# A change to a kernel

A Trainium2 kernel in raw Bass. Each change is traced through the code before it is run; then its result is given, and at the end why.

## The inputs

From the reference program:

~~~python
kernel_name = 'mk_seq_postln_d1_jaxref_r8_cc7ee3'
~~~

The reference program's inputs, by name, type and shape:

~~~text
L0_attn_x: float32 [4, 1024, 128]
L0_attn_Wq: float32 [128, 128]
L0_attn_bq: float32 [128]
L0_attn_Wk: float32 [128, 128]
L0_attn_bk: float32 [128]
L0_attn_Wv: float32 [128, 128]
L0_attn_bv: float32 [128]
L0_attn_Wo: float32 [128, 128]
L0_attn_bo: float32 [128]
L0_attn_phase_modulators: float32 [16, 16]
L0_attn_interference_weights: float32 [16]
L0_ffn_router_w: float32 [128, 9]
L0_ffn_router_b: float32 [9]
L0_ffn_w1: float32 [8, 128, 512]
L0_ffn_w2: float32 [8, 512, 128]
~~~

## The kernel

This version passes the check below. Parts that the changes do not touch are left out, as marked.

~~~python
from contextlib import ExitStack
import numpy as np
import concourse.bass as bass
from concourse import mybir
FP32 = mybir.dt.float32
I32 = mybir.dt.int32
ALU = mybir.AluOpType
ACT = mybir.ActivationFunctionType
AX = mybir.AxisListType
P = 128
B, S, E = 4, 1024, 128
H, D, W = 16, 8, 16
NE, F, NR = 8, 512, 9
KT = S // P
HALF = 512
NH = B * H
VC = 32
G = 4
QG = S // G
NCH = 2 * W
CK = KT // 2
SLOTS = 4
GT = 4
NG = B * S // (GT * P)
FC = F // P
SCALE = 1.0 / np.sqrt(D)
KERR = 2.7e-18 * 1000000.0
EPS = 1e-5
SAFE_SCORE = 9000.0
SAFE_PRODUCT = SAFE_SCORE / (SCALE * D)
MAGIC = 1.5 * 2.0 ** 23
TWO_PI = (6.28125, 0.0019352436065673828, 6.357301884918343e-08)
PI = 3.1415925
RSQRT_SEED = float(0x5F3759DF)
SP_FULLS, SP_FREES = KT + 2, KT + 1
def build(nc, x, wq, bq, wk, bk, wv, bv, wo, bo, pm, iw, rw, rb, w1, w2, out):
    qt_dram = nc.dram_tensor("qt_scratch", (B, P, S), FP32, kind="Internal").ap()
    kt_dram = nc.dram_tensor("kt_scratch", (B, P, S), FP32, kind="Internal").ap()
    v_dram = nc.dram_tensor("v_scratch", (B, P, KT, E), FP32, kind="Internal").ap()
    att_dram = nc.dram_tensor("att_scratch", (B * S // P, P, E), FP32, kind="Internal").ap()
    x_tiles = x.rearrange("b (t p) e -> (b t) p e", p=P)
    out_tiles = out.rearrange("b (t p) e -> (b t) p e", p=P)
    ctx = ExitStack()
    with ctx:
        def sb(name, shape, dt=FP32):
            return ctx.enter_context(nc.sbuf_tensor(name, shape, dt))
        def ps(name, shape):
            return ctx.enter_context(nc.psum_tensor(name, shape, FP32))
        def sem(name):
            return ctx.enter_context(nc.semaphore(name))
# ... lines 51 to 80 left out
        tr = ps("tr", [P, 2, HALF])
# ... lines 82 to 87 left out
        def apart(engine):
            engine.nop(nofuse=True)
        scale_step = sem("scale_step")
        sine_ready = sem("sine_ready")
        x_loaded = sem("x_loaded")
        xT_ready, xT_made = sem("xT_ready"), sem("xT_made")
        q_mm, k_mm, v_mm = sem("q_mm"), sem("k_mm"), sem("v_mm")
        q_made, k_made, v_made = sem("q_made"), sem("k_made"), sem("v_made")
        peak_made = sem("peak_made")
        qkv_stored = sem("qkv_stored")
        peak_rows, peak_step = sem("peak_rows"), sem("peak_step")
        xa = scores[:, 0, 0, :].rearrange("p (t e) -> p t e", e=E)
        xT = scores[:, 0, 1, :]
        CONST_DMAS = 12
        def sync_setup(sp):
            def everywhere(ap, n):
                return ap.rearrange("(o n) -> o n", o=1).to_broadcast([P, n])
            loads = [(wq_sb[:, :], wq), (wk_sb[:, :], wk), (wv_sb[:, :], wv), (wo_sb[:, :], wo),
                     (bq_sb[:, :], bq.rearrange("(p o) -> p o", o=1)),
                     (bk_sb[:, :], bk.rearrange("(p o) -> p o", o=1)),
                     (bv_sb[:, :], everywhere(bv, E)), (bo_sb[:, :], everywhere(bo, E)),
                     (rw_sb[:, :], rw), (rb_sb[:, :], everywhere(rb, NR)),
                     (pm_sb[:, :], everywhere(pm.rearrange("w h -> (w h)"), W * H)),
                     (wl_weight[:, :], everywhere(iw, W))]
            for dst, src in loads:
                sp.dma_start(dst, src).then_inc(consts_loaded, 16)
            with sp.Fori(0, B) as b:
                sp.wait_ge(xT_ready, b)
                sp.dma_start(xa, x_tiles[bass.ds(b * KT, KT)].rearrange("t p e -> p t e")).then_inc(x_loaded, 16)
                sp.wait_ge(q_made, b + 1)
                sp.dma_start(qt_dram[bass.ds(b, 1)].rearrange("o p s -> p (o s)"), qt[:, :]).then_inc(qkv_stored, 16)
                sp.wait_ge(k_made, b + 1)
                sp.dma_start(kt_dram[bass.ds(b, 1)].rearrange("o p s -> p (o s)"), kt_[:, :]).then_inc(qkv_stored, 16)
                sp.wait_ge(v_made, b + 1)
                sp.dma_start(v_dram[bass.ds(b, 1)].rearrange("o p t e -> p (o t) e"), vv[:, :, :]).then_inc(qkv_stored, 16)
        def pool_setup(pool):
            nc.gpsimd.memset(ident[:, :], 1.0)
            nc.gpsimd.memset(headmask[:, :], 1.0)
            for e in range(NR):
                nc.gpsimd.memset(rank[:, e:e + 1], float(NR - e))
            nc.gpsimd.memset(vh[:, :, :], 0.0).then_inc(mask_zeroed, 1)
            pool.wait_ge(mask_zeroed, 1)
            nc.gpsimd.memset(vh[:, :, D:D + 1], 1.0)
            nc.gpsimd.affine_select(out=ident[:, :], in_=ident[:, :], compare_op=ALU.is_equal, fill=0.0,
                                    base=0, pattern=[[-1, P]], channel_multiplier=1)
            nc.gpsimd.affine_select(out=headmask[:, :], in_=headmask[:, :], compare_op=ALU.is_ge, fill=0.0,
                                    base=0, pattern=[[-D, H]], channel_multiplier=1).then_inc(mask_zeroed, 1)
            pool.wait_ge(mask_zeroed, 2)
            nc.gpsimd.affine_select(out=headmask[:, :], in_=headmask[:, :], compare_op=ALU.is_ge, fill=0.0,
                                    base=D - 1, pattern=[[D, H]], channel_multiplier=-1).then_inc(consts_made, 1)
        def scalar_setup(act):
            act.wait_ge(scale_step, 5)
            nc.scalar.activation(trig[:, :], trig[:, :], ACT.Sin, scale=0.5).then_inc(sine_ready, 1)
            act.wait_ge(consts_loaded, 16 * CONST_DMAS)
            act.preload_act_table(ACT.Exp)
            with act.Fori(0, B) as b:
                act.wait_ge(q_mm, b + 1)
                act.wait_ge(qkv_stored, 48 * b)
                act.wait_ge(peak_made, b)
                nc.scalar.activation(qt[:, :], sc[:, 1, :], ACT.Identity, bias=bq_sb[:, 0:1]).then_inc(q_made, 1)
                act.wait_ge(k_mm, b + 1)
                nc.scalar.activation(kt_[:, :], sc[:, 0, :], ACT.Identity, bias=bk_sb[:, 0:1]).then_inc(k_made, 1)
        def tensor_setup(pe):
            pe.wait_ge(consts_made, 1)
            pe.wait_ge(consts_loaded, 16 * CONST_DMAS)
            with pe.Fori(0, B) as b:
                pe.wait_ge(x_loaded, 16 * (b + 1))
                pe.wait_ge(k_made, b)
                for t in range(KT):
                    last = nc.tensor.transpose(sc[:, 0, t * P:(t + 1) * P], xa[:, t, :], ident[:, :])
                last.then_inc(xT_ready, 1)
                pe.wait_ge(xT_made, b + 1)
                pe.wait_ge(q_made, b)
                for half in range(2):
                    cols = slice(half * HALF, (half + 1) * HALF)
                    last = nc.tensor.matmul(sc[:, 1, cols], wq_sb[:, :], xT[:, cols], start=True, stop=True)
                last.then_inc(q_mm, 1)
                for half in range(2):
                    cols = slice(half * HALF, (half + 1) * HALF)
                    last = nc.tensor.matmul(sc[:, 0, cols], wk_sb[:, :], xT[:, cols], start=True, stop=True)
                last.then_inc(k_mm, 1)
                pe.wait_ge(v_made, b)
                for t in range(KT):
                    last = nc.tensor.matmul(tr[:, t // 4, (t % 4) * P:(t % 4 + 1) * P], xT[:, t * P:(t + 1) * P],
                                            wv_sb[:, :], start=True, stop=True)
                last.then_inc(v_mm, 1)
            pe.wait_ge(peak_step, 1)
            for i in range(2):
                last = nc.tensor.matmul(pv[0:1, 0, i * P:(i + 1) * P], peak[:, i:i + 1], ident[:, :],
                                        start=True, stop=True)
            last.then_inc(peak_rows, 1)
        def vector_setup(dve):
# ... lines 180 to 191 left out
            nc.vector.tensor_tensor(pm_sb[:, :], trig[:, :], trig[:, :], ALU.mult).then_inc(scale_step, 1)
            dve.wait_ge(scale_step, 6)
            nc.vector.tensor_scalar(trig[:, :], pm_sb[:, :], -2.0, 1.0, ALU.mult, ALU.add).then_inc(scale_step, 1)
            dve.wait_ge(scale_step, 7)
            nc.vector.tensor_tensor(pm_sb[:, :], trig[:, :], trig[:, :], ALU.mult).then_inc(scale_step, 1)
            dve.wait_ge(scale_step, 8)
            nc.vector.tensor_scalar(scales[:, :], pm_sb[:, :], SCALE, None, ALU.mult).then_inc(scale_step, 1)
            with dve.Fori(0, B) as b:
                dve.wait_ge(xT_ready, b + 1)
                dve.wait_ge(v_mm, b)
                nc.vector.tensor_copy(xT, sc[:, 0, :]).then_inc(xT_made, 1)
                dve.wait_ge(v_mm, b + 1)
                dve.wait_ge(qkv_stored, 48 * b)
                nc.vector.tensor_tensor(vv[:, :, :], tr[:, :, :].rearrange("p a (t e) -> p (a t) e", e=E),
                                        bv_sb[:, :].rearrange("p (o e) -> p o e", o=1).to_broadcast([P, KT, E]),
                                        ALU.add).then_inc(v_made, 1)
                dve.wait_ge(q_made, b + 1)
                nc.vector.tensor_reduce(peak[:, bass.ds(b, 1)], qt[:, :], axis=AX.X, op=ALU.max,
                                        apply_absolute_value=True)
                dve.wait_ge(k_made, b + 1)
                nc.vector.tensor_reduce(peak[:, bass.ds(b + B, 1)], kt_[:, :], axis=AX.X, op=ALU.max,
                                        apply_absolute_value=True).then_inc(peak_made, 1)
            dve.wait_ge(peak_made, B)
            nc.vector.tensor_reduce(recip[:, 0, 0:2], peak[:, :].rearrange("p (i b) -> p i b", b=B), axis=AX.X, op=ALU.max).then_inc(peak_made, 1)
            dve.wait_ge(peak_made, B + 1)
            nc.vector.tensor_copy(peak[:, 0:2], recip[:, 0, 0:2]).then_inc(peak_step, 1)
            dve.wait_ge(peak_rows, 1)
            nc.vector.tensor_reduce(peak_row[:, :], pv[0:1, 0, 0:2 * P].rearrange("p (i q) -> p i q", q=P), axis=AX.X,
                                    op=ALU.max).then_inc(peak_step, 1)
            dve.wait_ge(peak_step, 2)
            nc.vector.tensor_tensor(product[:, :], peak_row[:, 0:1], peak_row[:, 1:2], ALU.mult).then_inc(peak_step, 1)
            dve.wait_ge(peak_step, 3)
            nc.vector.tensor_scalar(flag[:, :], product[:, :], SAFE_PRODUCT, None, ALU.is_lt).then_inc(flag_ready, 1)
        qk_loaded, v_loaded = sem("qk_loaded"), sem("v_loaded")
        att_made, att_stored = sem("att_made"), sem("att_stored")
        def load_qk(sp, b):
            sp.dma_start(qt[:, :], qt_dram[bass.ds(b, 1)].rearrange("o p s -> p (o s)")).then_inc(qk_loaded, 16)
            sp.dma_start(kt_[:, :], kt_dram[bass.ds(b, 1)].rearrange("o p s -> p (o s)")).then_inc(qk_loaded, 16)
        def load_v(sp, b):
            sp.dma_start(vv[:, :, :], v_dram[bass.ds(b, 1)].rearrange("o p t e -> p (o t) e")).then_inc(v_loaded, 16)
        def store_att(sp, b):
            for hb in range(2):
                dst = att_dram[bass.ds(b * KT, KT)].rearrange("(g two) p e -> two p g e", two=2)[hb]
                sp.dma_start(dst, att[:, hb * G:(hb + 1) * G, :]).then_inc(att_stored, 16)
        km_ready = sem("km_ready")
        sc_full = sem("sc_full")
        sc_free = sem("sc_free")
        colmax_ready = sem("colmax_ready")
        diff_ready = sem("diff_ready")
        probs_ready = sem("probs_ready")
        slot_free = sem("slot_free")
        vh_ready = sem("vh_ready")
        pv_read = sem("pv_read")
        tr_full, tr_read = sem("tr_full"), sem("tr_read")
        norm_step = sem("norm_step")
        def sync_main(sp):
            load_qk(sp, 0)
            load_v(sp, 0)
            with sp.Fori(1, B) as b:
                sp.wait_ge(sc_full, SP_FULLS * H * b)
                load_qk(sp, b)
                sp.wait_ge(vh_ready, H * b)
                load_v(sp, b)
                sp.wait_ge(att_made, H * b)
                store_att(sp, b - 1)
            sp.wait_ge(att_made, H * B)
            store_att(sp, B - 1)
        def pool_main(pool):
            pool.sem_inc(slot_free, SLOTS)
            with pool.Fori(0, NH) as n:
                pool.wait_ge(v_loaded, 16 * (n // H + 1))
                pool.wait_ge(slot_free, NCH * n + SLOTS)
                nc.gpsimd.tensor_copy(vh[:, :, 0:D], vv[:, :, bass.ds((n % H) * D, D)]).then_inc(vh_ready, 1)
        def scalar_main(act):
# ... lines 266 to 268 left out
            with act.Fori(0, NH) as n:
                with act.Fori(0, 4) as quad:
                    for i in range(8):
                        w, half = i // 2, i % 2
                        chunk = NCH * n + 8 * quad + i
                        if i < 2:
                            act.wait_ge(diff_ready, KT * n + CK * (half + 1))
                        if half == 0:
                            act.reg_load(scale, scale_bits[:, bass.ds((4 * quad + w) * H + n % H, 1)])
                        act.wait_ge(slot_free, chunk + 1)
                        apart(act)
                        nc.scalar.activation(ring[:, i % SLOTS, :],
                                             scores[:, bass.ds(n % 2, 1), half * CK:(half + 1) * CK, :].rearrange("p o k s -> p (o k s)"),
                                             ACT.Exp, scale=scale).then_inc(probs_ready, 1)
        def score_tile(pe, m, k, first=False):
            if k == 0:
# ... lines 285 to 287 left out
            elif k == 1:
                if not first:
                    pe.wait_ge(diff_ready, KT * m)
            else:
                pe.wait_ge(sc_free, SP_FREES * m + k - 1)
            for half in range(2):
# ... lines 294 to 296 left out
        def transpose_colmax(pe, m):
            pe.wait_ge(colmax_ready, m + 1)
            for t in range(KT):
                last = nc.tensor.transpose(sc[:, 0, t * P:(t + 1) * P], colmax[:, t * P:(t + 1) * P], ident[:, :])
            last.then_inc(sc_full, 1)
        def broadcast_rowmax(pe, m):
            pe.wait_ge(sc_free, SP_FREES * (m + 1))
            for t in range(KT):
                last = nc.tensor.matmul(sc[:, 1, t * P:(t + 1) * P], rowmax[:, t:t + 1].to_broadcast([P, P]),
                                        ident[:, :], start=True, stop=True)
            last.then_inc(sc_full, 1)
        def weigh_values(pe, n, w):
            bank, cols = (w // 2) % 2, slice((w % 2) * QG, (w % 2 + 1) * QG)
            if w == 0:
                pe.wait_ge(vh_ready, n + 1)
            for half in range(2):
                i = 2 * w + half
                pe.wait_ge(probs_ready, NCH * n + i + 1)
                for k in range(CK):
                    for g in range(G):
                        col = k * S + g * QG
                        last = nc.tensor.matmul(pv[g * VC:(g + 1) * VC, bank, cols], vh[:, half * CK + k, :],
                                                ring[:, i % SLOTS, col:col + QG],
                                                start=(half == 0 and k == 0), stop=(half == 1 and k == CK - 1))
                last.then_inc(slot_free, 1)
        def transpose_numer(pe, n, quad):
            pe.wait_ge(tr_read, 4 * n + quad)
            for pair in range(2):
                pe.wait_ge(pv_read, 8 * n + 2 * quad + pair + 1)
                for blk in range(4):
                    last = nc.tensor.transpose(tr[:, pair, blk * P:(blk + 1) * P],
                                               numer[:, pair, blk * P:(blk + 1) * P], ident[:, :])
            last.then_inc(tr_full, 1)
        def head_products(pe, n, nxt):
            for quad in range(4):
                if quad == 3 and nxt is not None:
                    transpose_colmax(pe, nxt)
                for wi in range(4):
                    if quad < 2 and nxt is not None:
                        score_tile(pe, nxt, 4 * quad + wi)
                    weigh_values(pe, n, 4 * quad + wi)
                    if quad == 3 and wi == 0 and nxt is not None:
                        broadcast_rowmax(pe, nxt)
                transpose_numer(pe, n, quad)
        def tensor_main(pe):
            pe.wait_ge(qk_loaded, 32)
# ... lines 343 to 349 left out
        def mask_keys(dve, m, first=False):
            if not first:
                dve.wait_ge(sc_full, SP_FULLS * m - 2)
            dve.wait_ge(qk_loaded, 32 * (m // H + 1) if not first else 32)
            nc.vector.tensor_scalar(km[:, :], kt_[:, :], headmask[:, bass.ds(m % H, 1)], None, ALU.mult).then_inc(km_ready, 1)
        def copy_scores(dve, m, k):
            dve.wait_ge(sc_full, SP_FULLS * m + k + 1)
            nc.vector.tensor_copy(scores[:, bass.ds(m % 2, 1), k, :].rearrange("p o s -> p (o s)"), sc[:, k % 2, :]).then_inc(sc_free, 1)
# ... lines 358 to 365 left out
        def row_max(dve, m):
            dve.wait_ge(sc_full, SP_FULLS * m + KT + 1)
            nc.vector.tensor_reduce(rowmax[:, :], sc[:, 0, :].rearrange("p (t k) -> p t k", k=P), axis=AX.X,
                                    op=ALU.max).then_inc(sc_free, 1)
        def subtract_max(dve, m, k):
            if k == 0:
                dve.wait_ge(sc_full, SP_FULLS * (m + 1))
            tile_ = scores[:, bass.ds(m % 2, 1), k, :].rearrange("p o s -> p (o s)")
            nc.vector.tensor_tensor(tile_, tile_, sc[:, 1, :], ALU.subtract).then_inc(diff_ready, 1)
        def copy_numer(dve, n, quad, pair):
            dve.wait_ge(slot_free, SLOTS + NCH * n + 8 * quad + 4 * (pair + 1))
            dve.wait_ge(tr_full, 4 * n + quad)
            nc.vector.tensor_copy(numer[:, pair, :], pv[:, pair, :]).then_inc(pv_read, 1)
        def normalise(dve, n, quad):
            dve.wait_ge(tr_full, 4 * n + quad + 1)
            blocks = tr[:, :, :].rearrange("p a (m c) -> p (a m) c", c=VC)
            nc.vector.reciprocal(recip[:, :, :].rearrange("p w t -> p (w t)"),
                                 blocks[:, :, D]).then_inc(norm_step, 1)
            dve.wait_ge(norm_step, 8 * n + 2 * quad + 1)
            nc.vector.tensor_tensor(coef[:, :, :], recip[:, :, :],
                                    wl_weight[:, 4 * quad:4 * quad + 4].rearrange("p (w o) -> p w o", o=1).to_broadcast([P, 4, 8]),
                                    ALU.mult).then_inc(norm_step, 1)
            dve.wait_ge(norm_step, 8 * n + 2 * quad + 2)
            nc.vector.tensor_tensor(parts[:, 4 * quad:4 * quad + 4, :, :].rearrange("p w t d -> p (w t) d"), blocks[:, :, 0:D],
                                    coef[:, :, :].rearrange("p w (t o) -> p (w t) o", o=1).to_broadcast([P, 32, D]),
                                    ALU.mult).then_inc(tr_read, 1)
        def sum_wavelengths(dve, n):
            dve.wait_ge(tr_read, 4 * (n + 1))
            dve.wait_ge(att_stored, 32 * (n // H))
            nc.vector.tensor_reduce(att[:, :, bass.ds((n % H) * D, D)], parts[:, :, :, :].rearrange("p w t d -> p t d w"),
                                    axis=AX.X, op=ALU.add).then_inc(att_made, 1)
        def vector_head(dve, n, nxt):
            if nxt is not None:
                mask_keys(dve, nxt)
                dve.wait_ge(probs_ready, NCH * n)
            for quad in range(4):
                for wi in range(4):
                    if nxt is not None:
                        if quad < 2:
                            copy_scores(dve, nxt, 4 * quad + wi)
                        elif quad == 2:
                            column_max(dve, nxt, wi)
                        elif wi == 0:
                            row_max(dve, nxt)
                        else:
                            for k in range(3 * (wi - 1), min(3 * wi, KT)):
                                subtract_max(dve, nxt, k)
                    if wi % 2 == 1:
                        copy_numer(dve, n, quad, wi // 2)
                normalise(dve, n, quad)
            sum_wavelengths(dve, n)
        def vector_main(dve):
# ... lines 418 to 427 left out
            vector_head(dve, NH - 1, None)
        gen_masked, gen_scores, gen_read = sem("gen_masked"), sem("gen_scores"), sem("gen_read")
        gen_step = sem("gen_step")
        gen_sine, gen_exp = sem("gen_sine"), sem("gen_exp")
        gen_angle, gen_shifted = sem("gen_angle"), sem("gen_shifted")
        gen_weighed = sem("gen_weighed")
        gen_tr, gen_tr_read, gen_pv = sem("gen_tr"), sem("gen_tr_read"), sem("gen_pv")
        g_raw, g_s, g_x, g_n, g_t, g_c = (scores[:, 0, i, :] for i in range(6))
        g_acc = scores[:, 0, 6, :]
        g_pT = scores[:, 0, 7, :]
        g_p = scores[:, 1, 0, :]
        g_max, g_neg, g_z, g_coef = (colmax[:, i:i + 1] for i in range(4))
        GEN_STEPS = 11
        def sync_general(sp):
            with sp.Fori(0, B) as b:
                sp.wait_ge(att_made, H * KT * b)
                load_qk(sp, b)
                load_v(sp, b)
                sp.wait_ge(att_made, H * KT * (b + 1))
                store_att(sp, b)
        def tensor_general(pe):
            with pe.Fori(0, NH) as n:
                with pe.Fori(0, KT) as t:
                    j = n * KT + t
                    pe.wait_ge(gen_masked, j + 1)
                    for half in range(2):
                        cols = slice(half * HALF, (half + 1) * HALF)
                        last = nc.tensor.matmul(sc[:, 0, cols], km[:, 0:P], kt_[:, cols], start=True, stop=True)
                    last.then_inc(gen_scores, 1)
                    pe.wait_ge(gen_weighed, 2 * W * (j + 1))
                    for k in range(KT):
                        last = nc.tensor.transpose(sc[:, 1, k * P:(k + 1) * P], g_acc[:, k * P:(k + 1) * P], ident[:, :])
                    last.then_inc(gen_tr, 1)
                    pe.wait_ge(gen_tr_read, j + 1)
                    for k in range(KT):
                        last = nc.tensor.matmul(pv[:, 0, 0:D], g_pT[:, k * P:(k + 1) * P],
                                                vv[:, k, bass.ds((n % H) * D, D)], start=(k == 0), stop=(k == KT - 1))
                    last.then_inc(gen_pv, 1)
# ... lines 466 to 470 left out
                    act.wait_ge(gen_shifted, j * W + w + 1)
                    nc.scalar.activation(g_p, g_t, ACT.Exp, bias=g_neg, accum_out=g_z).then_inc(gen_exp, 1)
        def vector_general(dve):
            with dve.Fori(0, NH) as n:
                with dve.Fori(0, KT) as t:
                    j = n * KT + t
                    dve.wait_ge(qk_loaded, 32 * (n // H + 1))
                    dve.wait_ge(v_loaded, 16 * (n // H + 1))
                    dve.wait_ge(gen_scores, j)
                    nc.vector.tensor_scalar(km[:, 0:P], qt[:, bass.ds(t * P, P)], headmask[:, bass.ds(n % H, 1)], None,
                                            ALU.mult).then_inc(gen_masked, 1)
                    dve.wait_ge(gen_scores, j + 1)
                    nc.vector.tensor_copy(g_raw, sc[:, 0, :])
                    dve.wait_ge(gen_tr, j)
                    nc.vector.memset(g_acc, 0.0).then_inc(gen_read, 1)
                    with dve.Fori(0, W) as w:
                        dve.wait_ge(gen_read, j + 1)
                        i = j * W + w
                        done = i * GEN_STEPS
                        nc.vector.tensor_scalar(g_s, g_raw, scales[:, bass.ds(w * H + n % H, 1)], None, ALU.mult).then_inc(gen_step, 1)
                        dve.wait_ge(gen_step, done + 1)
                        nc.vector.scalar_tensor_tensor(g_x, g_s, KERR, g_s, ALU.mult, ALU.mult).then_inc(gen_step, 1)
# ... lines 493 to 511 left out
                        dve.wait_ge(gen_exp, i + 1)
                        nc.vector.reciprocal(g_max, g_z).then_inc(gen_step, 1)
                        dve.wait_ge(gen_step, done + 11)
                        nc.vector.tensor_tensor(g_coef, g_max, wl_weight[:, bass.ds(w, 1)], ALU.mult).then_inc(gen_weighed, 1)
                        dve.wait_ge(gen_weighed, 2 * i + 1)
                        nc.vector.scalar_tensor_tensor(g_acc, g_p, g_coef, g_acc, ALU.mult, ALU.add).then_inc(gen_weighed, 1)
                        dve.wait_ge(gen_weighed, 2 * i + 2)
                        apart(dve)
                    dve.wait_ge(gen_tr, j + 1)
                    nc.vector.tensor_copy(g_pT, sc[:, 1, :]).then_inc(gen_tr_read, 1)
                    dve.wait_ge(gen_pv, j + 1)
                    dve.wait_ge(att_stored, 32 * (n // H))
                    nc.vector.tensor_copy(att[:, bass.ds((t % 2) * G + t // 2, 1), bass.ds((n % H) * D, D)].rearrange("p o d -> p (o d)"),
                                          pv[:, 0, 0:D]).then_inc(att_made, 1)
        weights = ring[:, :, :].rearrange("p s c -> p (s c)")
        w1_sb = weights[:, 0:NE * F].rearrange("p (e f) -> p e f", f=F)
        w2_sb = weights[:, NE * F:2 * NE * F].rearrange("p (e c d) -> p e c d", e=NE, d=E)
        pool_area = scores[:, :, :, :].rearrange("p a k s -> p (a k s)")
        def area(i, n=1):
            return pool_area[:, i * HALF:(i + n) * HALF]
        tiles = lambda a: a.rearrange("p (t e) -> p t e", e=E)
        xg, ag, aT, z, x1, x1T, z2, yo = (area(i) for i in range(8))
        hT = area(8, 2 * FC).rearrange("p (a c t) -> p a c t", a=2, t=HALF)
        stats = area(16)[:, 0:GT * 6].rearrange("p (t s) -> p t s", s=6)
        mv = area(17)[:, 0:GT * 2].rearrange("p (t s) -> p t s", s=2)
# ... lines 537 to 542 left out
        ff_attT, ff_attT_made = sem("ff_attT"), sem("ff_attT_made")
        ff_y, ff_x1, ff_x1T, ff_x1T_made = sem("ff_y"), sem("ff_x1"), sem("ff_x1T"), sem("ff_x1T_made")
        ff_logits, ff_logits_made, ff_exp = sem("ff_logits"), sem("ff_logits_made"), sem("ff_exp")
        ff_hidden, ff_gelu = sem("ff_hidden"), sem("ff_gelu")
        ff_expert, ff_added = sem("ff_expert"), sem("ff_added")
        ff_step = sem("ff_step")
        ff_out, ff_stored = sem("ff_out"), sem("ff_stored")
        def sync_ff(sp):
            sp.wait_ge(att_stored, 32 * B)
            sp.dma_start(w1_sb, w1.rearrange("e d f -> d e f")).then_inc(ff_weights, 16)
            sp.dma_start(w2_sb.rearrange("p e c d -> p (e c) d"), w2.rearrange("e (c p) d -> p (e c) d", p=P)).then_inc(ff_weights, 16)
            with sp.Fori(0, NG) as g:
                sp.wait_ge(ff_x1, g)
                sp.dma_start(tiles(xg), x_tiles[bass.ds(g * GT, GT)].rearrange("t p e -> p t e")).then_inc(ff_in, 16)
                sp.dma_start(tiles(ag), att_dram[bass.ds(g * GT, GT)].rearrange("t p e -> p t e")).then_inc(ff_in, 16)
                sp.wait_ge(ff_out, g + 1)
                sp.dma_start(out_tiles[bass.ds(g * GT, GT)].rearrange("t p e -> p t e"), tiles(yo)).then_inc(ff_stored, 16)
            sp.wait_ge(ff_stored, 16 * NG)
        def hidden(pe, g, e):
            for c in range(FC):
                i = e * FC + c
                if i < 4:
                    pe.wait_ge(ff_gelu, NE * FC * g)
                else:
                    pe.wait_ge(ff_gelu, NE * FC * g + i - 3)
                nc.tensor.matmul(sc[:, (i // 2) % 2, (i % 2) * HALF:(i % 2 + 1) * HALF], w1_sb[:, e, c * P:(c + 1) * P], x1T,
                                 start=True, stop=True).then_inc(ff_hidden, 1)
        def expert_out(pe, g, e):
            pe.wait_ge(ff_gelu, NE * FC * g + (e + 1) * FC)
            pe.wait_ge(ff_added, NE * g + e - 1 if e >= 1 else NE * g)
            for t in range(GT):
                for c in range(FC):
                    last = nc.tensor.matmul(tr[:, e % 2, t * P:(t + 1) * P], hT[:, e % 2, c, t * P:(t + 1) * P], w2_sb[:, e, c, :],
                                            start=(c == 0), stop=(c == FC - 1))
            last.then_inc(ff_expert, 1)
        def tensor_ff(pe):
            pe.wait_ge(ff_weights, 32)
            with pe.Fori(0, NG) as g:
                pe.wait_ge(ff_in, 32 * (g + 1))
                for t in range(GT):
                    last = nc.tensor.transpose(pv[:, 0, t * P:(t + 1) * P], tiles(ag)[:, t, :], ident[:, :])
                last.then_inc(ff_attT, 1)
                pe.wait_ge(ff_attT_made, g + 1)
                for t in range(GT):
                    last = nc.tensor.matmul(pv[:, 1, t * P:(t + 1) * P], aT[:, t * P:(t + 1) * P], wo_sb[:, :], start=True, stop=True)
                last.then_inc(ff_y, 1)
                pe.wait_ge(ff_x1, g + 1)
                for t in range(GT):
                    last = nc.tensor.transpose(pv[:, 0, t * P:(t + 1) * P], tiles(x1)[:, t, :], ident[:, :])
                last.then_inc(ff_x1T, 1)
                pe.wait_ge(ff_x1T_made, g + 1)
                for t in range(GT):
                    last = nc.tensor.matmul(pv[:, 1, t * NR:(t + 1) * NR], x1T[:, t * P:(t + 1) * P], rw_sb[:, :], start=True, stop=True)
                last.then_inc(ff_logits, 1)
                hidden(pe, g, 0)
                for e in range(NE):
                    if e + 1 < NE:
                        hidden(pe, g, e + 1)
                    expert_out(pe, g, e)
        def scalar_ff(act):
            with act.Fori(0, NG) as g:
                act.wait_ge(ff_logits_made, g + 1)
                nc.scalar.activation(ex, lg, ACT.Exp).then_inc(ff_exp, 1)
                for i in range(NE * FC):
                    act.wait_ge(ff_hidden, NE * FC * g + i + 1)
                    if i // FC >= 2 and i % FC == 0:
                        act.wait_ge(ff_expert, NE * g + i // FC - 1)
                    elif i % FC == 0:
                        act.wait_ge(ff_expert, NE * g)
                    nc.scalar.activation(hT[:, (i // FC) % 2, i % FC, :], sc[:, (i // 2) % 2, (i % 2) * HALF:(i % 2 + 1) * HALF],
                                         ACT.Gelu).then_inc(ff_gelu, 1)
        def vector_ff(dve):
            steps = [0]
            def body(g, total):
                def then(ins):
                    ins.then_inc(ff_step, 1)
                    steps[0] += 1
                    dve.wait_ge(ff_step, total * g + steps[0])
                def layer_norm(src, dst, signal):
                    for t in range(GT):
                        last = nc.vector.bn_stats(stats[:, t, :], tiles(src)[:, t, :])
                    then(last)
                    apart(dve)
                    for t in range(GT):
                        last = nc.vector.bn_aggr(mv[:, t, :], stats[:, t, :])
                    then(last)
                    then(nc.vector.tensor_scalar(var_, mv[:, :, 1], EPS, None, ALU.add))
                    then(nc.vector.tensor_scalar(y_.bitcast(I32), var_.bitcast(I32), -0.5, RSQRT_SEED, ALU.mult, ALU.add))
                    for _ in range(4):
                        then(nc.vector.tensor_tensor(t_, y_, y_, ALU.mult))
                        then(nc.vector.scalar_tensor_tensor(t_, t_, -0.5, var_, ALU.mult, ALU.mult))
                        then(nc.vector.scalar_tensor_tensor(y_, t_, 1.5, y_, ALU.add, ALU.mult))
                    for t in range(GT):
                        last = nc.vector.tensor_scalar(tiles(dst)[:, t, :], tiles(src)[:, t, :], mv[:, t, 0:1], y_[:, t:t + 1],
                                                       ALU.subtract, ALU.mult)
                    last.then_inc(signal, 1)
                def wide(a):
                    return a.rearrange("p (t o) -> p t o", o=1).to_broadcast([P, GT, NR])
                def pick(dst, src):
                    then(nc.vector.tensor_reduce(m4, src, axis=AX.X, op=ALU.max))
                    then(nc.vector.tensor_tensor(eq, src, wide(m4), ALU.is_equal))
                    then(nc.vector.tensor_tensor(eq, eq, rank[:, :].rearrange("p (o r) -> p o r", o=1).to_broadcast([P, GT, NR]), ALU.mult))
                    then(nc.vector.tensor_reduce(m4, eq, axis=AX.X, op=ALU.max))
                    then(nc.vector.tensor_tensor(dst, eq, wide(m4), ALU.is_equal))
# ... lines 647 to 651 left out
                then(nc.vector.tensor_tensor(z, z, pv[:, 1, :], ALU.add))
                layer_norm(z, x1, ff_x1)
                dve.wait_ge(ff_x1T, g + 1)
                nc.vector.tensor_copy(x1T, pv[:, 0, :]).then_inc(ff_x1T_made, 1)
# ... lines 656 to 666 left out
                pick(oh2, lg)
                then(nc.vector.tensor_tensor(oh, oh, oh2, ALU.add))
                then(nc.vector.tensor_tensor(gates, oh, pr, ALU.mult))
                for t in range(GT):
                    last = nc.vector.scalar_tensor_tensor(tiles(z2)[:, t, :], tiles(x1)[:, t, :], gates[:, t, NE:NE + 1],
                                                          tiles(x1)[:, t, :], ALU.mult, ALU.add)
                then(last)
                for e in range(NE):
                    dve.wait_ge(ff_expert, NE * g + e + 1)
                    if e:
                        dve.wait_ge(ff_added, NE * g + e)
                    for t in range(GT):
                        last = nc.vector.scalar_tensor_tensor(tiles(z2)[:, t, :], tr[:, e % 2, t * P:(t + 1) * P], gates[:, t, e:e + 1],
                                                              tiles(z2)[:, t, :], ALU.mult, ALU.add)
                    last.then_inc(ff_added, 1)
                dve.wait_ge(ff_added, NE * (g + 1))
                dve.wait_ge(ff_stored, 16 * g)
                layer_norm(z2, yo, ff_out)
                return steps[0]
            with dve.Fori(0, NG) as g:
                n = body(g, FF_STEPS)
                assert n == FF_STEPS, n
        FF_STEPS = 53
        @block.sync
        def _(sp):
            sync_setup(sp)
            sp.wait_ge(qkv_stored, 48 * B)
            sp.wait_ge(flag_ready, 1)
            safe = sp.value_load(flag[0:1, 0:1], min_val=0, max_val=1)
            with sp.If(safe == 1):
                sync_main(sp)
            with sp.Else():
                sync_general(sp)
            sync_ff(sp)
        @block.gpsimd
        def _(pool):
            pool_setup(pool)
            pool.wait_ge(flag_ready, 1)
            safe = pool.value_load(flag[0:1, 0:1], min_val=0, max_val=1)
            with pool.If(safe == 1):
                pool_main(pool)
            with pool.Else():
                pool.nop()
        @block.scalar
        def _(act):
            scalar_setup(act)
            act.wait_ge(flag_ready, 1)
            safe = act.value_load(flag[0:1, 0:1], min_val=0, max_val=1)
            with act.If(safe == 1):
                scalar_main(act)
            with act.Else():
                scalar_general(act)
            scalar_ff(act)
        @block.tensor
        def _(pe):
            tensor_setup(pe)
            pe.wait_ge(flag_ready, 1)
            safe = pe.value_load(flag[0:1, 0:1], min_val=0, max_val=1)
            with pe.If(safe == 1):
                tensor_main(pe)
            with pe.Else():
                tensor_general(pe)
            tensor_ff(pe)
        @block.vector
        def _(dve):
            vector_setup(dve)
            dve.wait_ge(flag_ready, 1)
            safe = dve.value_load(flag[0:1, 0:1], min_val=0, max_val=1)
            with dve.If(safe == 1):
                vector_main(dve)
            with dve.Else():
                vector_general(dve)
            vector_ff(dve)
_INS = ["L0_attn_x", "L0_attn_Wq", "L0_attn_bq", "L0_attn_Wk", "L0_attn_bk", "L0_attn_Wv", "L0_attn_bv",
        "L0_attn_Wo", "L0_attn_bo", "L0_attn_phase_modulators", "L0_attn_interference_weights",
        "L0_ffn_router_w", "L0_ffn_router_b", "L0_ffn_w1", "L0_ffn_w2"]
def kernel(**inputs):
# ... lines 744 to 747 left out
    for name in _INS:
        a = np.ascontiguousarray(inputs[name])
        arrays[f"in_{name}"] = a
        args.append(nc.dram_tensor(f"in_{name}", a.shape, mybir.dt.from_np(a.dtype), kind="ExternalInput").ap())
    args.append(nc.dram_tensor("out", (B, S, E), FP32, kind="ExternalOutput").ap())
# ... lines 753 to 756 left out
~~~

## The check

Each version is built for the chip and then run in the instruction-level simulator with its race detector on. The run must end, and the outputs must be finite and agree with the reference within bounds. A version can fail by a data race, a semaphore race, a deadlock, NaN or inf, wrong values, a read of memory that it has not written, or a refusal by the build. The simulator fills memory that was never written with NaN and refuses most reads of bytes that still belong to an earlier tile.

## Change 1, to the kernel above

~~~diff
--- before.py
+++ after.py
@@ -32,6 +32,7 @@
 TWO_PI = (6.28125, 0.0019352436065673828, 6.357301884918343e-08)
 PI = 3.1415925
 RSQRT_SEED = float(0x5F3759DF)
+START = 1
 SP_FULLS, SP_FREES = KT + 2, KT + 1
 def build(nc, x, wq, bq, wk, bk, wv, bv, wo, bo, pm, iw, rw, rb, w1, w2, out):
     qt_dram = nc.dram_tensor("qt_scratch", (B, P, S), FP32, kind="Internal").ap()
@@ -112,15 +113,19 @@
             for dst, src in loads:
                 sp.dma_start(dst, src).then_inc(consts_loaded, 16)
             with sp.Fori(0, B) as b:
-                sp.wait_ge(xT_ready, b)
+                sp.wait_ge(xT_ready, b + START)
                 sp.dma_start(xa, x_tiles[bass.ds(b * KT, KT)].rearrange("t p e -> p t e")).then_inc(x_loaded, 16)
-                sp.wait_ge(q_made, b + 1)
+                sp.wait_ge(q_made, b + 1 + START)
                 sp.dma_start(qt_dram[bass.ds(b, 1)].rearrange("o p s -> p (o s)"), qt[:, :]).then_inc(qkv_stored, 16)
-                sp.wait_ge(k_made, b + 1)
+                sp.wait_ge(k_made, b + 1 + START)
                 sp.dma_start(kt_dram[bass.ds(b, 1)].rearrange("o p s -> p (o s)"), kt_[:, :]).then_inc(qkv_stored, 16)
-                sp.wait_ge(v_made, b + 1)
+                sp.wait_ge(v_made, b + 1 + START)
                 sp.dma_start(v_dram[bass.ds(b, 1)].rearrange("o p t e -> p (o t) e"), vv[:, :, :]).then_inc(qkv_stored, 16)
         def pool_setup(pool):
+            for started in (xT_ready, q_made, k_made, v_mm, v_made, peak_made, qkv_stored, probs_ready, tr_full,
+                            tr_read, att_made, att_stored, gen_scores, gen_tr, ff_x1, ff_gelu, ff_expert,
+                            ff_added, ff_stored):
+                pool.sem_inc(started, START)
             nc.gpsimd.memset(ident[:, :], 1.0)
             nc.gpsimd.memset(headmask[:, :], 1.0)
             for e in range(NR):
@@ -142,8 +147,8 @@
             act.preload_act_table(ACT.Exp)
             with act.Fori(0, B) as b:
                 act.wait_ge(q_mm, b + 1)
-                act.wait_ge(qkv_stored, 48 * b)
-                act.wait_ge(peak_made, b)
+                act.wait_ge(qkv_stored, 48 * b + START)
+                act.wait_ge(peak_made, b + START)
                 nc.scalar.activation(qt[:, :], sc[:, 1, :], ACT.Identity, bias=bq_sb[:, 0:1]).then_inc(q_made, 1)
                 act.wait_ge(k_mm, b + 1)
                 nc.scalar.activation(kt_[:, :], sc[:, 0, :], ACT.Identity, bias=bk_sb[:, 0:1]).then_inc(k_made, 1)
@@ -152,12 +157,12 @@
             pe.wait_ge(consts_loaded, 16 * CONST_DMAS)
             with pe.Fori(0, B) as b:
                 pe.wait_ge(x_loaded, 16 * (b + 1))
-                pe.wait_ge(k_made, b)
+                pe.wait_ge(k_made, b + START)
                 for t in range(KT):
                     last = nc.tensor.transpose(sc[:, 0, t * P:(t + 1) * P], xa[:, t, :], ident[:, :])
                 last.then_inc(xT_ready, 1)
                 pe.wait_ge(xT_made, b + 1)
-                pe.wait_ge(q_made, b)
+                pe.wait_ge(q_made, b + START)
                 for half in range(2):
                     cols = slice(half * HALF, (half + 1) * HALF)
                     last = nc.tensor.matmul(sc[:, 1, cols], wq_sb[:, :], xT[:, cols], start=True, stop=True)
@@ -166,7 +171,7 @@
                     cols = slice(half * HALF, (half + 1) * HALF)
                     last = nc.tensor.matmul(sc[:, 0, cols], wk_sb[:, :], xT[:, cols], start=True, stop=True)
                 last.then_inc(k_mm, 1)
-                pe.wait_ge(v_made, b)
+                pe.wait_ge(v_made, b + START)
                 for t in range(KT):
                     last = nc.tensor.matmul(tr[:, t // 4, (t % 4) * P:(t % 4 + 1) * P], xT[:, t * P:(t + 1) * P],
                                             wv_sb[:, :], start=True, stop=True)
@@ -197,23 +202,23 @@
             dve.wait_ge(scale_step, 8)
             nc.vector.tensor_scalar(scales[:, :], pm_sb[:, :], SCALE, None, ALU.mult).then_inc(scale_step, 1)
             with dve.Fori(0, B) as b:
-                dve.wait_ge(xT_ready, b + 1)
-                dve.wait_ge(v_mm, b)
+                dve.wait_ge(xT_ready, b + 1 + START)
+                dve.wait_ge(v_mm, b + START)
                 nc.vector.tensor_copy(xT, sc[:, 0, :]).then_inc(xT_made, 1)
-                dve.wait_ge(v_mm, b + 1)
-                dve.wait_ge(qkv_stored, 48 * b)
+                dve.wait_ge(v_mm, b + 1 + START)
+                dve.wait_ge(qkv_stored, 48 * b + START)
                 nc.vector.tensor_tensor(vv[:, :, :], tr[:, :, :].rearrange("p a (t e) -> p (a t) e", e=E),
                                         bv_sb[:, :].rearrange("p (o e) -> p o e", o=1).to_broadcast([P, KT, E]),
                                         ALU.add).then_inc(v_made, 1)
-                dve.wait_ge(q_made, b + 1)
+                dve.wait_ge(q_made, b + 1 + START)
                 nc.vector.tensor_reduce(peak[:, bass.ds(b, 1)], qt[:, :], axis=AX.X, op=ALU.max,
                                         apply_absolute_value=True)
-                dve.wait_ge(k_made, b + 1)
+                dve.wait_ge(k_made, b + 1 + START)
                 nc.vector.tensor_reduce(peak[:, bass.ds(b + B, 1)], kt_[:, :], axis=AX.X, op=ALU.max,
                                         apply_absolute_value=True).then_inc(peak_made, 1)
-            dve.wait_ge(peak_made, B)
+            dve.wait_ge(peak_made, B + START)
             nc.vector.tensor_reduce(recip[:, 0, 0:2], peak[:, :].rearrange("p (i b) -> p i b", b=B), axis=AX.X, op=ALU.max).then_inc(peak_made, 1)
-            dve.wait_ge(peak_made, B + 1)
+            dve.wait_ge(peak_made, B + 1 + START)
             nc.vector.tensor_copy(peak[:, 0:2], recip[:, 0, 0:2]).then_inc(peak_step, 1)
             dve.wait_ge(peak_rows, 1)
             nc.vector.tensor_reduce(peak_row[:, :], pv[0:1, 0, 0:2 * P].rearrange("p (i q) -> p i q", q=P), axis=AX.X,
@@ -252,9 +257,9 @@
                 load_qk(sp, b)
                 sp.wait_ge(vh_ready, H * b)
                 load_v(sp, b)
-                sp.wait_ge(att_made, H * b)
+                sp.wait_ge(att_made, H * b + START)
                 store_att(sp, b - 1)
-            sp.wait_ge(att_made, H * B)
+            sp.wait_ge(att_made, H * B + START)
             store_att(sp, B - 1)
         def pool_main(pool):
             pool.sem_inc(slot_free, SLOTS)
@@ -311,7 +316,7 @@
                 pe.wait_ge(vh_ready, n + 1)
             for half in range(2):
                 i = 2 * w + half
-                pe.wait_ge(probs_ready, NCH * n + i + 1)
+                pe.wait_ge(probs_ready, NCH * n + i + 1 + START)
                 for k in range(CK):
                     for g in range(G):
                         col = k * S + g * QG
@@ -320,7 +325,7 @@
                                                 start=(half == 0 and k == 0), stop=(half == 1 and k == CK - 1))
                 last.then_inc(slot_free, 1)
         def transpose_numer(pe, n, quad):
-            pe.wait_ge(tr_read, 4 * n + quad)
+            pe.wait_ge(tr_read, 4 * n + quad + START)
             for pair in range(2):
                 pe.wait_ge(pv_read, 8 * n + 2 * quad + pair + 1)
                 for blk in range(4):
@@ -374,10 +379,10 @@
             nc.vector.tensor_tensor(tile_, tile_, sc[:, 1, :], ALU.subtract).then_inc(diff_ready, 1)
         def copy_numer(dve, n, quad, pair):
             dve.wait_ge(slot_free, SLOTS + NCH * n + 8 * quad + 4 * (pair + 1))
-            dve.wait_ge(tr_full, 4 * n + quad)
+            dve.wait_ge(tr_full, 4 * n + quad + START)
             nc.vector.tensor_copy(numer[:, pair, :], pv[:, pair, :]).then_inc(pv_read, 1)
         def normalise(dve, n, quad):
-            dve.wait_ge(tr_full, 4 * n + quad + 1)
+            dve.wait_ge(tr_full, 4 * n + quad + 1 + START)
             blocks = tr[:, :, :].rearrange("p a (m c) -> p (a m) c", c=VC)
             nc.vector.reciprocal(recip[:, :, :].rearrange("p w t -> p (w t)"),
                                  blocks[:, :, D]).then_inc(norm_step, 1)
@@ -390,14 +395,14 @@
                                     coef[:, :, :].rearrange("p w (t o) -> p (w t) o", o=1).to_broadcast([P, 32, D]),
                                     ALU.mult).then_inc(tr_read, 1)
         def sum_wavelengths(dve, n):
-            dve.wait_ge(tr_read, 4 * (n + 1))
-            dve.wait_ge(att_stored, 32 * (n // H))
+            dve.wait_ge(tr_read, 4 * (n + 1) + START)
+            dve.wait_ge(att_stored, 32 * (n // H) + START)
             nc.vector.tensor_reduce(att[:, :, bass.ds((n % H) * D, D)], parts[:, :, :, :].rearrange("p w t d -> p t d w"),
                                     axis=AX.X, op=ALU.add).then_inc(att_made, 1)
         def vector_head(dve, n, nxt):
             if nxt is not None:
                 mask_keys(dve, nxt)
-                dve.wait_ge(probs_ready, NCH * n)
+                dve.wait_ge(probs_ready, NCH * n + START)
             for quad in range(4):
                 for wi in range(4):
                     if nxt is not None:
@@ -440,10 +445,10 @@
         GEN_STEPS = 11
         def sync_general(sp):
             with sp.Fori(0, B) as b:
-                sp.wait_ge(att_made, H * KT * b)
+                sp.wait_ge(att_made, H * KT * b + START)
                 load_qk(sp, b)
                 load_v(sp, b)
-                sp.wait_ge(att_made, H * KT * (b + 1))
+                sp.wait_ge(att_made, H * KT * (b + 1) + START)
                 store_att(sp, b)
         def tensor_general(pe):
             with pe.Fori(0, NH) as n:
@@ -476,12 +481,12 @@
                     j = n * KT + t
                     dve.wait_ge(qk_loaded, 32 * (n // H + 1))
                     dve.wait_ge(v_loaded, 16 * (n // H + 1))
-                    dve.wait_ge(gen_scores, j)
+                    dve.wait_ge(gen_scores, j + START)
                     nc.vector.tensor_scalar(km[:, 0:P], qt[:, bass.ds(t * P, P)], headmask[:, bass.ds(n % H, 1)], None,
                                             ALU.mult).then_inc(gen_masked, 1)
-                    dve.wait_ge(gen_scores, j + 1)
+                    dve.wait_ge(gen_scores, j + 1 + START)
                     nc.vector.tensor_copy(g_raw, sc[:, 0, :])
-                    dve.wait_ge(gen_tr, j)
+                    dve.wait_ge(gen_tr, j + START)
                     nc.vector.memset(g_acc, 0.0).then_inc(gen_read, 1)
                     with dve.Fori(0, W) as w:
                         dve.wait_ge(gen_read, j + 1)
@@ -517,10 +522,10 @@
                         nc.vector.scalar_tensor_tensor(g_acc, g_p, g_coef, g_acc, ALU.mult, ALU.add).then_inc(gen_weighed, 1)
                         dve.wait_ge(gen_weighed, 2 * i + 2)
                         apart(dve)
-                    dve.wait_ge(gen_tr, j + 1)
+                    dve.wait_ge(gen_tr, j + 1 + START)
                     nc.vector.tensor_copy(g_pT, sc[:, 1, :]).then_inc(gen_tr_read, 1)
                     dve.wait_ge(gen_pv, j + 1)
-                    dve.wait_ge(att_stored, 32 * (n // H))
+                    dve.wait_ge(att_stored, 32 * (n // H) + START)
                     nc.vector.tensor_copy(att[:, bass.ds((t % 2) * G + t // 2, 1), bass.ds((n % H) * D, D)].rearrange("p o d -> p (o d)"),
                                           pv[:, 0, 0:D]).then_inc(att_made, 1)
         weights = ring[:, :, :].rearrange("p s c -> p (s c)")
@@ -548,28 +553,28 @@
         ff_step = sem("ff_step")
         ff_out, ff_stored = sem("ff_out"), sem("ff_stored")
         def sync_ff(sp):
-            sp.wait_ge(att_stored, 32 * B)
+            sp.wait_ge(att_stored, 32 * B + START)
             sp.dma_start(w1_sb, w1.rearrange("e d f -> d e f")).then_inc(ff_weights, 16)
             sp.dma_start(w2_sb.rearrange("p e c d -> p (e c) d"), w2.rearrange("e (c p) d -> p (e c) d", p=P)).then_inc(ff_weights, 16)
             with sp.Fori(0, NG) as g:
-                sp.wait_ge(ff_x1, g)
+                sp.wait_ge(ff_x1, g + START)
                 sp.dma_start(tiles(xg), x_tiles[bass.ds(g * GT, GT)].rearrange("t p e -> p t e")).then_inc(ff_in, 16)
                 sp.dma_start(tiles(ag), att_dram[bass.ds(g * GT, GT)].rearrange("t p e -> p t e")).then_inc(ff_in, 16)
                 sp.wait_ge(ff_out, g + 1)
                 sp.dma_start(out_tiles[bass.ds(g * GT, GT)].rearrange("t p e -> p t e"), tiles(yo)).then_inc(ff_stored, 16)
-            sp.wait_ge(ff_stored, 16 * NG)
+            sp.wait_ge(ff_stored, 16 * NG + START)
         def hidden(pe, g, e):
             for c in range(FC):
                 i = e * FC + c
                 if i < 4:
-                    pe.wait_ge(ff_gelu, NE * FC * g)
+                    pe.wait_ge(ff_gelu, NE * FC * g + START)
                 else:
-                    pe.wait_ge(ff_gelu, NE * FC * g + i - 3)
+                    pe.wait_ge(ff_gelu, NE * FC * g + i - 3 + START)
                 nc.tensor.matmul(sc[:, (i // 2) % 2, (i % 2) * HALF:(i % 2 + 1) * HALF], w1_sb[:, e, c * P:(c + 1) * P], x1T,
                                  start=True, stop=True).then_inc(ff_hidden, 1)
         def expert_out(pe, g, e):
-            pe.wait_ge(ff_gelu, NE * FC * g + (e + 1) * FC)
-            pe.wait_ge(ff_added, NE * g + e - 1 if e >= 1 else NE * g)
+            pe.wait_ge(ff_gelu, NE * FC * g + (e + 1) * FC + START)
+            pe.wait_ge(ff_added, (NE * g + e - 1 if e >= 1 else NE * g) + START)
             for t in range(GT):
                 for c in range(FC):
                     last = nc.tensor.matmul(tr[:, e % 2, t * P:(t + 1) * P], hT[:, e % 2, c, t * P:(t + 1) * P], w2_sb[:, e, c, :],
@@ -586,7 +591,7 @@
                 for t in range(GT):
                     last = nc.tensor.matmul(pv[:, 1, t * P:(t + 1) * P], aT[:, t * P:(t + 1) * P], wo_sb[:, :], start=True, stop=True)
                 last.then_inc(ff_y, 1)
-                pe.wait_ge(ff_x1, g + 1)
+                pe.wait_ge(ff_x1, g + 1 + START)
                 for t in range(GT):
                     last = nc.tensor.transpose(pv[:, 0, t * P:(t + 1) * P], tiles(x1)[:, t, :], ident[:, :])
                 last.then_inc(ff_x1T, 1)
@@ -606,9 +611,9 @@
                 for i in range(NE * FC):
                     act.wait_ge(ff_hidden, NE * FC * g + i + 1)
                     if i // FC >= 2 and i % FC == 0:
-                        act.wait_ge(ff_expert, NE * g + i // FC - 1)
+                        act.wait_ge(ff_expert, NE * g + i // FC - 1 + START)
                     elif i % FC == 0:
-                        act.wait_ge(ff_expert, NE * g)
+                        act.wait_ge(ff_expert, NE * g + START)
                     nc.scalar.activation(hT[:, (i // FC) % 2, i % FC, :], sc[:, (i // 2) % 2, (i % 2) * HALF:(i % 2 + 1) * HALF],
                                          ACT.Gelu).then_inc(ff_gelu, 1)
         def vector_ff(dve):
@@ -672,15 +677,15 @@
                                                           tiles(x1)[:, t, :], ALU.mult, ALU.add)
                 then(last)
                 for e in range(NE):
-                    dve.wait_ge(ff_expert, NE * g + e + 1)
+                    dve.wait_ge(ff_expert, NE * g + e + 1 + START)
                     if e:
-                        dve.wait_ge(ff_added, NE * g + e)
+                        dve.wait_ge(ff_added, NE * g + e + START)
                     for t in range(GT):
                         last = nc.vector.scalar_tensor_tensor(tiles(z2)[:, t, :], tr[:, e % 2, t * P:(t + 1) * P], gates[:, t, e:e + 1],
                                                               tiles(z2)[:, t, :], ALU.mult, ALU.add)
                     last.then_inc(ff_added, 1)
-                dve.wait_ge(ff_added, NE * (g + 1))
-                dve.wait_ge(ff_stored, 16 * g)
+                dve.wait_ge(ff_added, NE * (g + 1) + START)
+                dve.wait_ge(ff_stored, 16 * g + START)
                 layer_norm(z2, yo, ff_out)
                 return steps[0]
             with dve.Fori(0, NG) as g:
@@ -690,7 +695,7 @@
         @block.sync
         def _(sp):
             sync_setup(sp)
-            sp.wait_ge(qkv_stored, 48 * B)
+            sp.wait_ge(qkv_stored, 48 * B + START)
             sp.wait_ge(flag_ready, 1)
             safe = sp.value_load(flag[0:1, 0:1], min_val=0, max_val=1)
             with sp.If(safe == 1):
~~~

### Trace

**Step 1. The diff, hunk by hunk.**
- Constants: adds `START = 1`.
- `sync_setup`: `xT_ready`, `q_made`, `k_made`, `v_made` waits each grow by START.
- `pool_setup`: a loop of `pool.sem_inc(started, START)` over 19 semaphores, ahead of the first memset.
- `scalar_setup`: `qkv_stored`, `peak_made` waits.
- `tensor_setup`: `k_made`, `q_made`, `v_made` waits.
- `vector_setup`: `xT_ready`, `v_mm`, `qkv_stored`, `q_made`, `k_made`, `peak_made` waits.
- `sync_main`: two `att_made` waits.
- `weigh_values`, `transpose_numer`: `probs_ready`, `tr_read`.
- `copy_numer`, `normalise`, `sum_wavelengths`, `vector_head`: `tr_full`, `tr_read`, `att_stored`, `probs_ready`.
- General path: `att_made`, `gen_scores`, `gen_tr`, `att_stored`.
- Feed-forward: `att_stored`, `ff_x1`, `ff_stored`, `ff_gelu`, `ff_expert`, `ff_added`.
- Sync block: `qkv_stored` at 48*B + START.
No buffer, bank, shape or index changes.

**Step 2. Names.** `pool_setup` uses `probs_ready`, `ff_x1` and others that are bound further down in `build`. Its body runs only from `@block.gpsimd`, at the end of `build`, after `ff_out, ff_stored = sem("ff_out"), sem("ff_stored")`. All 19 names are bound by then, and START is a module global.

**Step 3. Is any wait on a raised semaphore left unshifted?** Each name is followed through the printed lines.
- `xT_ready`: SP and DVE, both shifted. `q_made`: SP, PE, DVE. `k_made`: the same three. `v_mm`: DVE twice. `v_made`: SP, PE. `peak_made`: ACT, then DVE at B and B + 1. `qkv_stored`: ACT, DVE, SP.
- `probs_ready`: `weigh_values`, `vector_head`. `tr_full`: two sites. `tr_read`: two. `att_made`: four. `att_stored`: three.
- `gen_scores`: two. `gen_tr`: two.
- `ff_x1`: SP, PE. `ff_gelu`: three. `ff_expert`: three. `ff_added`: three. `ff_stored`: two.
All carry START. In the reverse direction, no semaphore outside the list has a shifted wait: `x_loaded`, `xT_made`, `q_mm`, `k_mm`, `vh_ready`, `pv_read`, `slot_free`, `gen_pv` and `ff_out` keep their old numbers.

**Step 4. Hidden lines.** Parts of `body`, `column_max`, `kernel`, `scalar_general`, `scalar_main`, `score_tile`, `tensor_main`, `vector_ff`, `vector_general`, `vector_main` and `vector_setup` are left out, so a wait there on a raised name cannot be ruled out or asserted.

**Step 5. Can the first trip be met by the wrong increment?** At b = 0, SP waits `xT_ready` >= 1. The candidates are the pool's increment and PE's `last.then_inc(xT_ready, 1)`. PE's follows `pe.wait_ge(x_loaded, 16 * (b + 1))`, and that load is issued after SP's wait, so only the pool's can serve. DVE then waits for 2, which needs both. PE's second increment needs `x_loaded` = 32, which SP issues after `v_made` >= 2, itself raised by DVE after the wait for 2. The wait for 2 is therefore met by one fixed set.

**Step 6. The other setup counts.** PE at b = 0 waits `k_made` >= 1, `q_made` >= 1 and `v_made` >= 1. ACT's and DVE's increments of these follow PE's own `q_mm`, `k_mm`, `v_mm` of the same trip, so the pool's is the only one possible. DVE waits `v_mm` >= 1 before `xT_made`; PE raises `v_mm` only after `xT_made`. At b = 3, `q_made` waits are 4 (PE) and 5 (SP, DVE), against 1 + 3 and 1 + 4. `peak_made` ends at B + START = 5, then 6 after the first final reduce. These agree.

**Step 7. Is the pool's increment ordered before the real ones?** The 19 increments stand before the memsets on the pool's one instruction stream; `consts_made` comes from the last `affine_select`, after two `mask_zeroed` waits. PE begins with `pe.wait_ge(consts_made, 1)`. Every increment of a raised name by PE, and by ACT or DVE through `q_mm`, `v_mm` and the flag, follows this. SP's stores follow `q_made` >= 2. The chain reaches every producer.

**Step 8. Semaphores that DMAs also increment.** `qkv_stored`, `att_stored` and `ff_stored` now start at 1. The Trainium skill's page DMA: Bandwidth & Descriptors says to dedicate a DMA's semaphore, to have it at 0 at first DMA use and to wait for multiples of 16. This is a real departure from that advice. Does it break a count? At b = 1, ACT waits for 49 = 1 + 3 × 16. Only all sixteen parts of all three stores reach 49; with one part missing the value is 48. No later store can fill the gap: the q store of b = 1 needs `q_made` = 3, which ACT raises after its own wait for 49. The same page says that only the full 16 means the data has landed, and 49 demands exactly that for each.
At b = 0 the wait is for 1. DVE may reach it with the q store in flight, but the pool's 1 is already ordered earlier, and the wait protects nothing then, as 48 * 0 did.
`att_stored`: n = 8 waits for 33 = 1 + 2 × 16; SP's next stores require `att_made` of head 15, behind that wait. `sync_ff` waits for 129 = 1 + 4 × 32. `ff_stored` waits for 1 + 16g and at the end 16 * NG + 1, NG = 8, so 129. Whether a builder check refuses the mixture cannot be read here.

**Step 9. Main path trips.** n = 0, quad 0: `copy_numer` waits `tr_full` >= 1, given; PE's `transpose_numer` waits `tr_read` >= 1, given; `normalise` waits for 2, after PE's first. n = 63, quad 3: 4 × 63 + 3 + 2 = 257 = 1 + 256. `weigh_values` at the last chunk waits `probs_ready` = 32 × 63 + 31 + 2 = 2049 = 1 + 2048. `sync_main` waits `att_made` 9, 17, 25 and last 33 = 1 + H*B with H = 8 per batch as loop stride (H is 16 in the constants).

**Step 10. Correction.** H = 16, so the `att_made` waits are 17, 33, 49 and last 65, against 1 + 16 per batch; NH = 64 heads. The `att_stored` boundary in step 8 falls at n = 16 rather than 8, still with 33; the guarding head is 31. The conclusion stands.

**Step 11. General and feed-forward.** j = 0: `gen_scores` >= 1, then 2 after PE's product, which needs `gen_masked`. Feed-forward: `hidden` waits `ff_gelu` 1 for i < 4, 2 at i = 4; i = 31 waits 29. In `expert_out` the new parentheses in `(NE * g + e - 1 if e >= 1 else NE * g) + START` put START on both arms: e = 0 gives 1, e = 7 gives 7. ACT at i = 8 waits `ff_expert` 2, the first expert done.

**Step 12. Weighing.** Every visible threshold moved with its count, so the change is a uniform offset. The riskiest spot is the offset on the DMA-fed semaphores, closed by 48 * b + START demanding all 48 store parts plus the pool's ordered 1. The remaining doubt is a builder rule on such semaphores and the unseen lines. The forecast is a pass.

Verdict before the run: it passes the check (chance of passing: 77 in 100).

### Result

The version passed the check.

## Why change 1 passed

A near version failed with a data race:

~~~text
PsumBankConflict: PSUM bank conflict (core 0): PE WRITE(tr) and the earlier DVE READ(tr) both use PSUM bank 2, partitions 0-31, and nothing orders them: the earlier instruction is DVE instruction #2840 and engine PE is only synchronized with DVE instructions through #2816.
[cut]
~~~

From that version to this one:

~~~diff
--- before.py
+++ after.py
@@ -575,5 +575,5 @@
         def expert_out(pe, g, e):
             pe.wait_ge(ff_gelu, NE * FC * g + (e + 1) * FC + START)
-            pe.wait_ge(ff_added, NE * g + e - 1 if e >= 1 else NE * g + START)
+            pe.wait_ge(ff_added, (NE * g + e - 1 if e >= 1 else NE * g) + START)
             for t in range(GT):
                 for c in range(FC):
~~~

The easiest place to break was `expert_out`. Expert e writes `tr[:, e % 2, ...]`, the half that DVE reads for expert e - 2, so `ff_added` must show e - 1 additions in the group. The pool's `sem_inc` already puts 1 in it, so the threshold must rise by one on both arms. `(NE * g + e - 1 if e >= 1 else NE * g) + START` does so, since Python's conditional expression binds looser than `+`.

The near version had `NE * g + e - 1 if e >= 1 else NE * g + START`: START reached only the `else` arm. At g = 0, e = 2 its wait for 1 is met by the pool alone; the passing line demands 2, the pool's 1 plus expert 0's addition. The other wait, on `ff_gelu`, leads to ScalarE, whose waits lead to PE's `ff_hidden` and `ff_expert` and to DVE's `ff_logits_made`, which comes before DVE's read, and so not to that read.

The message fits: PE writes `tr` while a DVE read of `tr` in PSUM bank 2 is unordered. It prints no g or e, so the first pair is likely expert 2 against expert 0. The ordering count comes from the code, and the Trainium skill's PSUM page states that two engines in one bank and quadrant at once collide. The remaining visible waits on raised semaphores carry START.

The trace in hindsight. Step 11 decided it: it names the new parentheses and finds START on both arms, 1 at e = 0 and 7 at e = 7. Step 12 nevertheless ranked the DMA-fed semaphores as riskiest, and the near run shows that `ff_added` was the exposed place.

Two steps used H = 8, and step 10 corrected both. Step 8, "n = 8 waits for 33": with H = 16 that wait is for 1, and 33 comes first at n = 16, guarded by head 31. Step 9, "9, 17, 25 and last 33": the values are 17, 33, 49 and 65.

The pass settles, in the simulator, step 4's left-out lines on the path that ran, and step 8's builder doubt. The DMA page's advice that a semaphore be 0 at first DMA use stays unsettled for a chip (not run).

To carry over. When semaphores get a starting count and every wait is shifted to match, check that the shift reaches both arms of each conditional threshold, then count what the lowest waits still prove about the buffer being reused.
